# A change to a kernel

A Trainium2 kernel in raw Bass. Each change is traced through the code before it is run; then its result is given, and at the end why.

## The kernel

This version passes the check below. Parts that the changes do not touch are left out, as marked.

~~~python
import itertools
from contextlib import ExitStack
import concourse.bass as bass
from concourse import mybir
ALU = mybir.AluOpType
ACT = mybir.ActivationFunctionType
F32 = mybir.dt.float32
BF16 = mybir.dt.bfloat16
F16 = mybir.dt.float16
I32 = mybir.dt.int32
F8 = mybir.dt.float8e5
U16 = mybir.dt.uint16
AX = mybir.AxisListType.X
P = 128
HALF = 512
LN_EPS = 1e-5
BN_EPS = 1e-5
NORM_EPS = 1e-12
DENSE_ROW = 10.0
FAST_ROUNDS = 4
ROUND = float(2 ** 23)
# ... lines 22 to 28 stand in the diff
        self.NB = self.N // P
        self.T = self.B * self.NB
        self.NH = self.N // HALF
        self.HB = HALF // P
        assert self.D == P and self.B % 2 == 0 and self.N % HALF == 0
def per_pair(engine, B, body):
    if B > 2:
        with engine.Fori(0, B // 2 - 1) as g:
            for parity in range(2):
                body(g * 2 + parity, parity, False)
    for parity in range(2):
        body(B - 2 + parity, parity, parity == 1)
def block_rows(tensor3, b, nb):
    g = tensor3[b] if isinstance(b, int) else tensor3[bass.ds(b, 1)].rearrange("o m n -> (o m) n")
    return g[nb * P:(nb + 1) * P, :]
def graph(tensor3, b):
    if isinstance(b, int):
        return tensor3[b].rearrange("(t p) n -> p t n", p=P)
    return tensor3[bass.ds(b, 1)].rearrange("o (t p) n -> p (o t) n", p=P)
def tiles(tensor, b, nb):
    return tensor[:, bass.ds(b * nb, nb)] if not isinstance(b, int) else tensor[:, b * nb:(b + 1) * nb]
def along_features(col, d):
    return col.unsqueeze(2).to_broadcast([P, col.shape[1], d])
def along_tiles(row, t):
    return row.unsqueeze(1).to_broadcast([P, t, row.shape[1]])
def norm_buffers(sb, sem, tag, NB, D, sink=F32):
    return dict(stat=sb(f"{tag}_stat", [P, 6, NB], F32), junk=None if sink is None else sb(f"{tag}_junk", [P, NB, D], sink),
                mean_ready=sem(f"{tag}_mean_ready"), std_ready=sem(f"{tag}_std_ready"), scale_ready=sem(f"{tag}_scale_ready"),
                passed=sem(f"{tag}_passed"))
# ... lines 58 to 68 left out
def norm_root(nc, act, K, x, w, b, D):
# ... lines 70 to 72 left out
    act.sem_inc(w["passed"], 1)
# ... lines 74 to 77 left out
def norm_apply(nc, act, x, out, w, b, done):
    s = w["stat"]
    act.wait_ge(w["scale_ready"], b + 1)
    act.sem_inc(w["passed"], 1)
# ... lines 82 to 84 left out
class GraphStream:
    def __init__(self, z, sb, sem, sources):
        self.B, self.NB, self.sources, self.stage = z.B, z.NB, sources, 0
        self.buffers = [sb(f"adjT{i}", [P, z.NB, z.N], F32) for i in range(2)]
        self.loaded = [sem(f"loaded{i}") for i in range(2)]
    def load(self, sp, source, b, par):
        hb = self.NB // 2
        for c in range(2):
            sp.dma_start(self.buffers[par][:, c * hb:(c + 1) * hb, :],
                         graph(source, b)[:, c * hb:(c + 1) * hb, :]).then_inc(self.loaded[par], 16)
    def wait_loaded(self, engine, b, par):
        engine.wait_ge(self.loaded[par], (b - par) * 16 + (32 + self.stage * self.B * 16))
    def sync_program(self, sp, used, issued):
        if self.stage == 0:
            for b in range(2):
                self.load(sp, self.sources[0], b, b)
        def body(b, par, last):
            more = not (isinstance(b, int) and b >= self.B - 2)
            if more or self.stage + 1 < len(self.sources):
                sp.wait_ge(used, b + 1)
                sp.sem_inc(issued, 1)
                self.load(sp, self.sources[self.stage + (0 if more else 1)], b + 2 if more else par, par)
        per_pair(sp, self.B, body)
# ... lines 108 to 119 left out
    def sb(self, name, shape, dt):
        return self.stack.enter_context(self.nc.sbuf_tensor(f"{self.tag}_{name}", shape, dt))
    def ps(self, name, shape, dt=F32):
        return self.stack.enter_context(self.nc.psum_tensor(f"{self.tag}_{name}", shape, dt))
    def sem(self, name):
        self.sems.append(self.nc.alloc_semaphore(f"{self.tag}_{name}"))
        return self.sems[-1]
def load_constants(nc, A, K, queue, done):
    vecs = [(A["L0_gnn_W_b"], V_WB), (A["L1_gnn_b1"], V_B1), (A["L1_gnn_b2"], V_B2), (A["L1_gnn_b3"], V_B3),
            (A["L1_gnn_bl"], V_BL), (A["L1_gnn_g1"], V_G1), (A["L1_gnn_g2"], V_G2), (A["L1_gnn_g3"], V_G3),
            (A["L1_gnn_be1"], V_E1), (A["L1_gnn_be2"], V_E2), (A["L1_gnn_be3"], V_E3), (A["L2_gnn_bias"], V_BIAS2)]
    weights = [("Wr0", A["L1_gnn_Wr1"]), ("Wr1", A["L1_gnn_Wr2"]), ("Wr2", A["L1_gnn_Wr3"]),
               ("Wx0", A["L1_gnn_Wx1"]), ("Wx1", A["L1_gnn_Wx2"]), ("Wx2", A["L1_gnn_Wx3"]),
               ("W2", A["L2_gnn_weight"]), ("U", A["L3_gnn_U"])]
# ... lines 134 to 137 left out
    queue.dma_start(K["Wl"][:], A["L1_gnn_Wl"].rearrange("(t p) e -> p t e", p=P)).then_inc(done, 16)
    return 16 * (len(vecs) + len(weights) + 1)
def attention_phase(nc, z, A, K):
    B, N, NB, D, T = z.B, z.N, z.NB, z.D, z.T
    W, PITCH = D + 2, D + 8
    CB = 2
    NC = NB // CB
    NA = 3
    order = [(i + 1) % B for i in range(B)]
    with Scope(nc, "att") as s:
        adjT = [s.sb("adjT0", [P, NB, N], F32), K["keepadj"]]
# ... lines 149 to 153 left out
        G = [s.sb(f"G{i}", [P, NB], F32) for i in range(2)]
# ... lines 155 to 170 left out
        chunk_loaded = [[s.sem(f"chunk_loaded{i}_{c}") for c in range(NC)] for i in range(2)]
# ... lines 172 to 177 left out
        sums_ready, sums_done, adj_used, bits_ready, columns_ready = (s.sem(n) for n in (
            "sums_ready", "sums_done", "adj_used", "bits_ready", "columns_ready"))
# ... lines 180 to 184 left out
        with nc.Block() as block:
            @block.sync
            def _(sp):
                def load_x(i):
                    sp.dma_start(x_rows(i), graph(A["x"], order[i])).then_inc(x_loaded, 16)
                    if i > 0:
                        return
                    sp.wait_ge(x_loaded, 16)
                def load_adjacency(i, c):
                    sl = slice(c * CB, (c + 1) * CB)
                    sp.dma_start(adjT[i % 2][:, sl, :], graph(A["adj_cols"], order[i])[:, sl, :])\
                        .then_inc(chunk_loaded[i % 2][c], 16)
                load_x(0)
                for i in range(2):
                    for c in range(NC):
# ... lines 200 to 202 left out
                sp.dma_start(maski[:], A["nodemask"].rearrange("b (t p) -> (b t) p", p=P)).then_inc(mask_loaded, 16)
                load_constants(nc, A, K, sp, rest_loaded)
                for i in range(2, B):
                    sp.wait_ge(adj_used, i - 1)
                    for c in range(NC):
                        sp.wait_ge(bits_ready, (i - 2) * NC + c + 1)
                        sp.wait_ge(columns_ready, (i - 2) * NC + c + 1)
                        load_adjacency(i, c)
                sp.wait_ge(rest_loaded, n_rest)
            @block.gpsimd
            def _(pool):
# ... lines 214 to 227 left out
                def products(i):
# ... lines 229 to 231 left out
                    for k in range(2):
                        last = p.tensor_tensor(prod[:, k], h[i % 2][:], along_tiles(K["av"][:, k, :], NB), ALU.mult)
                        pool.drain()
                    pool.sem_inc(prod_ready, 1)
                def right_hand_side(i):
                    pool.wait_ge(exp_ready, i + 1)
                    if i >= 2:
                        pool.wait_ge(adj_used, i - 1)
# ... lines 240 to 267 left out
            def _(pe):
# ... lines 269 to 276 left out
                def attention(i):
                    pe.wait_ge(rhs_ready, i + 1)
                    for c in range(NC):
# ... lines 280 to 290 left out
                    pe.drain().then_inc(adj_used, 1)
# ... lines 292 to 298 left out
            def _(act):
                act.dma_start(Ww[:], A["L0_gnn_W_w"]).then_inc(small_loaded, 16)
                for i in range(2):
                    act.dma_start(acol[:, i:i + 1], A["L0_gnn_a_w"][i * P:(i + 1) * P].rearrange("(p o) -> p o", o=1))\
                        .then_inc(small_loaded, 16)
                act.dma_start(wbcol[:], A["L0_gnn_W_b"].rearrange("(p o) -> p o", o=1)).then_inc(small_loaded, 16)
                act.dma_start(ab[:], A["L0_gnn_a_b"].rearrange("(o d) -> o d", o=1).partition_broadcast(P))\
# ... lines 306 to 311 left out
                def scores(i):
                    act.wait_ge(score_ready, i + 1)
                    nc.scalar.activation(G[i % 2][:], sj[:, 0, :], ACT.Exp, bias=K["ac"][:, 0:1])
                    nc.scalar.activation(E[i % 2][:], sj[:, 1, :], ACT.Exp, bias=K["ac"][:, 1:2]).then_inc(exp_ready, 1)
                def column_sums(i, c):
# ... lines 317 to 322 left out
                    act.sem_inc(columns_ready, 1)
# ... lines 324 to 342 left out
            def _(dve):
# ... lines 344 to 349 left out
                def score_sums(i):
# ... lines 351 to 354 left out
                    dve.sem_inc(prod_used, 1)
                def bits(i, c):
                    dve.wait_ge(chunk_loaded[i % 2][c], 16 * (i // 2 + 1))
                    sl = slice(c * CB, (c + 1) * CB)
                    v.tensor_scalar(K["T8"][:, order[i], sl, :], adjT[i % 2][:, sl, :], 0.0, None, ALU.is_gt, saturate=False).then_inc(bits_ready, 1)
                def finish(i, k):
# ... lines 361 to 365 left out
                    gk = G[i % 2][:, 4 * k:4 * k + 4].rearrange("p (k e) -> p k e", e=2)
# ... lines 367 to 372 left out
                    for e in range(4):
                        xs = K["X"][:, tile + e, :]
                        last = v.scalar_tensor_tensor(xs, a[:, e // 2, e % 2, 0:D], q4[:, 2, e // 2, e % 2:e % 2 + 1], xs,
# ... lines 376 to 393 left out
                v.tensor_copy(K["back8"][:, N - P:N], dstep[:], saturate=False)
                v.tensor_copy(K["fore8"][:, 0:P], dfore[:], saturate=False)
                v.tensor_scalar(K["minus8"][:], K["ident16"][:], -1.0, None, ALU.mult, saturate=False)
                v.tensor_copy(K["ident8"][:], K["ident16"][:], saturate=False)
                v.tensor_copy(K["low8"][:], dlow[:], saturate=False)
                dve.wait_ge(mask_loaded, 16)
                v.tensor_copy(maskf, maski[:]).then_inc(mask_ready, 1)
                for i in range(B):
                    bits(i, 0)
                    bits(i, 1)
# ... lines 404 to 407 left out
                    bits(i, 2)
                    bits(i, 3)
# ... lines 410 to 418 left out
def removal_phase(nc, z, A, K):
    B, N, NB = z.B, z.N, z.NB
# ... lines 421 to 423 left out
    def far_pieces(nb):
        f0 = (nb + 1) * P
        return [(lo, min(lo + HALF, N)) for lo in range(f0, N, HALF)]
    with Scope(nc, "rem") as s:
# ... lines 428 to 433 left out
        dist = [s.sb(f"dist{i}", [P, N], F16) for i in range(TF)]
# ... lines 435 to 460 left out
        with nc.Block() as block:
            @block.tensor
            def _(pe):
# ... lines 464 to 472 left out
                def codes(nb, c):
                    o = take()
                    n0 = nb * P
                    for e in range(2):
                        b = 2 * c + e
                        blocks = list(range(nb + 1, NB)) + [nb]
                        for mb in blocks:
                            k = P if mb == nb else wide(nb)
                            u0 = N - P if mb == nb else N - 2 * P if mb == nb + 1 else 0
# ... lines 482 to 493 left out
                def far_codes(nb, graphs):
                    n0 = nb * P
                    for b in graphs:
                        for lo, hi in far_pieces(nb):
                            o = take()
                            for mb in range(NB - 1, lo // P - 1, -1):
                                top = min(hi, (mb + 1) * P)
                                u0 = lo - mb * P + N - P
# ... lines 502 to 518 left out
                def lost(nb, spans, par, hits, n, done):
                    i = nb % 2
                    pe.wait_ge(par, n)
                    for h in spans:
                        sl = slice(h * P, (h + 1) * P)
                        for b in range(B):
                            t.matmul(pk[:, h, b:b + 1], final[i][:, b, sl], ev[:, b:b + 1], start=(h == 0 and b == 0), stop=False,
                                     skip_group_check=True)
                            add(pk[:, h, b:b + 1], entry[i][:, b, sl], sp_[:, b:b + 1])
# ... lines 528 to 578 left out
            def _(act):
# ... lines 580 to 612 left out
                def current(nb, graphs):
                    for b in graphs:
                        for lo, hi in far_pieces(nb):
                            o = take()
                            a.activation(T8[:, b, nb, lo:hi], o[:, 0:hi - lo], ACT.Relu, bias=minus1[:, 0:1], saturate=False)
# ... lines 618 to 647 left out
            def _(dve):
# ... lines 649 to 652 left out
                def parameters(nb, k, ready):
# ... lines 654 to 661 left out
                    v.scalar_tensor_tensor(dn, count, DENSE_ROW, ok, ALU.is_gt, ALU.mult)
# ... lines 663 to 696 left out
                def staying(nb, graphs):
                    n0 = nb * P
                    for b in graphs:
# ... lines 700 to 702 left out
                        if nb < NB - 1:
                            v.tensor_scalar(stay_of(nb, b, n0 + P, N), d[:, P:N - n0].rearrange("p (m n) -> p m n", n=P),
                                            column("kd", nb, b), None, ALU.not_equal, saturate=False)
                        diag = T8[:, b, nb, n0:n0 + P]
                        v.scalar_tensor_tensor(diag, d[:, 0:P], column("kd", nb, b), diag, ALU.not_equal, ALU.mult,
                                               saturate=False)\
# ... lines 709 to 752 left out
def keep_phase(nc, z, A, K, scratch):
    B, N, NB, NH, HB = z.B, z.N, z.NB, z.NH, z.HB
# ... lines 755 to 758 left out
    NC, CB = NB // 2, 2
    NP, NW = len(pieces), NB * NH
    T8 = K["T8"]
    with Scope(nc, "keep") as s:
        adjT = [K["keepadj"], s.sb("adjT1", [P, NB, N], F32)]
        low = [s.sb(f"low{i}", [P, low0[NB]], BF16) for i in range(2)]
        dist = [s.sb(f"dist{i}", [P, HALF], F16) for i in range(NR)]
        keptsum = s.sb("keptsum", [P, N], F32)
# ... lines 767 to 769 left out
        chunk_loaded = [[s.sem(f"chunk_loaded{i}_{c}") for c in range(NC)] for i in range(2)]
# ... lines 771 to 773 left out
        stored = [s.sem(f"stored{c}") for c in range(NC)]
        with nc.Block() as block:
            @block.sync
            def _(sp):
                def load_adjacency(b, c):
                    sl = slice(c * CB, (c + 1) * CB)
                    sp.dma_start(adjT[b % 2][:, sl, :], graph(A["adj_cols"], b)[:, sl, :]).then_inc(chunk_loaded[b % 2][c], 16)
                for c in range(NC):
                    load_adjacency(1, c)
                for b in range(B):
                    for c in range(NC):
                        sl = slice(c * CB, (c + 1) * CB)
                        sp.wait_ge(masked, b * NW + (c + 1) * CB * NH)
                        sp.dma_start(graph(scratch["keptT"], b)[:, sl, :], adjT[b % 2][:, sl, :]).then_inc(stored[c], 16)
                    if b + 2 < B:
                        for c in range(NC):
                            sp.wait_ge(stored[c], b * 16 + 16)
                            sp.wait_ge(summed, b * (NB - 1) + (c + 1) * CB - 1)
                            load_adjacency(b + 2, c)
                for c in range(NC):
                    sp.wait_ge(stored[c], 16 * B)
            @block.tensor
            def _(pe):
# ... lines 797 to 833 left out
                for b in range(B):
# ... lines 835 to 840 left out
                    pe.sem_inc(low_turned, 1)
# ... lines 842 to 859 left out
            def _(dve):
# ... lines 861 to 872 left out
                for b in range(B):
                    a = adjT[b % 2]
                    for pb in range(NB):
# ... lines 876 to 879 left out
                        for hf in range(NH):
                            n = b * NW + pb * NH + hf
                            sl = slice(hf * HALF, (hf + 1) * HALF)
                            dve.wait_ge(mask_ready, n + 1)
                            v.scalar_tensor_tensor(a[:, pb, sl], pmask[n % NM][:], -0.5, a[:, pb, sl], ALU.is_lt, ALU.mult)
# ... lines 885 to 896 left out
def sage_phase(nc, z, A, K, stream, layer):
    B, N, NB, NH, HB, D = z.B, z.N, z.NB, z.NH, z.HB, z.D
    first = layer == 0
    with Scope(nc, f"sage{layer}") as s:
        adjT = stream.buffers
        h = [s.sb(f"h{i}", [P, NB, D], F32) for i in range(2)]
        hT = s.sb("hT", [P, N], F32)
        aggT = s.sb("aggT", [P, N], F32)
# ... lines 905 to 916 left out
        agg = s.ps("agg", [P, N])
        tp = s.ps("tp", [P, N])
        o1 = s.ps("o1", [P, NB, D])
        o2 = s.ps("o2", [P, NB, D])
        sem = {n: s.sem(n) for n in (
            "adj_used", "issued", "h_ready", "tp_ready", "hT_ready", "agg_half", "aggT_half", "o1_ready", "o2_ready", "y_ready",
            "ones_ready", "passed", "y_read", "o_read", "out_ready", "w_ready", "len_ready", "r_ready", "tot_ready", "totals", "bn_var", "bn_std")}
        r = K["r"]
        with nc.Block() as block:
            @block.sync
            def _(sp):
                stream.sync_program(sp, sem["adj_used"], sem["issued"])
            @block.tensor
            def _(pe):
                t = nc.tensor
                def body(b, par, last):
                    pe.wait_ge(sem["h_ready"], b + 1)
                    for ib in range(NB):
                        mm = t.transpose(tp[:, ib * P:(ib + 1) * P], h[par][:, ib, :], K["ident"][:])
                    mm.then_inc(sem["tp_ready"], 1)
                    stream.wait_loaded(pe, b, par)
                    for hf in range(NH):
                        for jb in range(NB):
                            mm = t.matmul(agg[:, hf * HALF:(hf + 1) * HALF], h[par][:, jb, :],
                                          adjT[par][:, jb, hf * HALF:(hf + 1) * HALF], start=(jb == 0), stop=(jb == NB - 1))
                        mm.then_inc(sem["agg_half"], 1)
                    pe.drain().then_inc(sem["adj_used"], 1)
                    pe.wait_ge(sem["hT_ready"], b + 1)
                    pe.wait_ge(sem["o_read"], b + 1)
                    if not first:
                        for ib in range(NB):
                            mm = t.matmul(o1[:, ib, :], hT[:, ib * P:(ib + 1) * P], K["Wl"][:, layer - 1, :], start=True, stop=True)
                        mm.then_inc(sem["y_ready"], 1)
                    for ib in range(NB):
                        mm = t.matmul(o2[:, ib, :], hT[:, ib * P:(ib + 1) * P], K[f"Wx{layer}"][:], start=True, stop=True)
                    mm.then_inc(sem["o2_ready"], 1)
                    if not first:
                        pe.wait_ge(sem["y_read"], b + 1)
                    for hf in range(NH):
                        pe.wait_ge(sem["aggT_half"], b * NH + hf + 1)
                        for ib in range(hf * HB, (hf + 1) * HB):
                            mm = t.matmul(o1[:, ib, :], aggT[:, ib * P:(ib + 1) * P], K[f"Wr{layer}"][:], start=True, stop=True)
                    mm.then_inc(sem["o1_ready"], 1)
                per_pair(pe, B, body)
# ... lines 961 to 964 left out
            def _(act):
                def x_tile(b):
                    return lambda t: K["X"][:, bass.ds(b * NB + t, 1)].rearrange("p o d -> p (o d)")
                def body(b, par, last):
                    act.wait_ge(sem["tp_ready"], b + 1)
                    nc.scalar.activation(hT[:], tp[:], ACT.Copy).then_inc(sem["hT_ready"], 1)
                    if first and not last:
                        norm_apply(nc, act, x_tile(b + 1), h[1 - par][:], w, b + 1, sem["h_ready"])
                        if not (isinstance(b, int) and b + 2 >= B):
                            norm_root(nc, act, K, x_tile(b + 2), w, b + 2, D)
                    for hf in range(NH):
                        act.wait_ge(sem["agg_half"], b * NH + hf + 1)
                        sl = slice(hf * HALF, (hf + 1) * HALF)
                        nc.scalar.activation(aggT[:, sl], agg[:, sl], ACT.Copy).then_inc(sem["aggT_half"], 1)
                    act.drain()
                    act.wait_ge(sem["out_ready"], b + 1)
                    for ib in range(NB):
                        nc.scalar.activation(junk[:, ib, :], o[:, ib, :], ACT.Square, accum_out=nrm[:, 0, ib:ib + 1])
                    act.drain()
                    nc.scalar.activation(nrm[:, 1, :], nrm[:, 0, :], ACT.Sqrt).then_inc(sem["len_ready"], 1)
                    act.wait_ge(sem["w_ready"], b + 1)
                    act.sem_inc(sem["passed"], 1)
                    for ib in range(NB):
                        last_r = nc.scalar.activation(r[:, bass.ds(b * NB + ib, 1)].rearrange("p o d -> p (o d)"), o[:, ib, :],
                                                      ACT.Relu, scale=nrm[:, 4, ib:ib + 1])
                    last_r.then_inc(sem["r_ready"], 1)
# ... lines 991 to 994 left out
                per_pair(act, B, body)
# ... lines 996 to 1001 left out
            def _(dve):
                v = nc.vector
                dve.sem_inc(sem["o_read"], 1)
# ... lines 1005 to 1045 left out
                def body(b, par, last):
                    if first:
                        if not (isinstance(b, int) and b + 2 >= B):
                            prepare(b + 2, par)
                    elif not last:
                        prepare(b + 1, 1 - par)
                    finish(b, par)
                    batch_sums(b)
                per_pair(dve, B, body)
# ... lines 1055 to 1058 left out
                n_all = float(B * N)
# ... lines 1060 to 1062 left out
                v.tensor_tensor(mv[:, 2, :], mv[:, 0, :], mv[:, 0, :], ALU.mult)
                dve.drain()
                v.tensor_tensor(mv[:, 1, :], mv[:, 1, :], mv[:, 2, :], ALU.subtract)
                dve.drain()
                v.tensor_scalar(mv[:, 1, :], mv[:, 1, :], BN_EPS, None, ALU.add).then_inc(sem["bn_var"], 1)
                dve.wait_ge(sem["bn_std"], 1)
                v.reciprocal(mv[:, 3, :], mv[:, 2, :])
                dve.drain()
                v.tensor_tensor(K["bnscale"], mv[:, 3, :], K["vec"][:, V_G1 + layer, :], ALU.mult)
                dve.drain()
                v.tensor_tensor(mv[:, 1, :], mv[:, 0, :], K["bnscale"], ALU.mult)
                dve.drain()
                v.tensor_tensor(K["bnshift"], K["vec"][:, V_E1 + layer, :], mv[:, 1, :], ALU.subtract)
def gcn_phase(nc, z, A, K, stream):
    B, N, NB, NH, HB, D = z.B, z.N, z.NB, z.NH, z.HB, z.D
    with Scope(nc, "gcn") as s:
        adjT = stream.buffers
        h = s.sb("h", [P, NB, D], F32)
        hT = s.sb("hT", [P, N], F32)
        h3 = s.sb("h3", [P, NB, D], F32)
        t1 = s.sb("t1", [P, NB, D], F32)
        t3 = s.sb("t3", [P, NB, D], F32)
        y = s.sb("y", [P, 4, D], F32)
# ... lines 1086 to 1093 stand in the diff
        w["junk"] = K["vec"][:, V_WB:V_B3 + 1, :].rearrange("p a d -> p (a d)").bitcast(BF16).rearrange("p (t d) -> p t d", d=D)
        tp = s.ps("tp", [P, N])
        pr = [s.ps(f"pr{i}", [P, NB, D]) for i in range(2)]
        acc = [s.ps(f"acc{i}", [P, 4, D]) for i in range(2)]
        sem = {n: s.sem(n) for n in (
            "adj_used", "issued", "h3_ready", "h_ready", "tp_ready", "hT_ready", "pr_ready", "sup_ready", "sums_ready",
            "sums_read", "deg_ready", "dinv_ready", "bl_added", "bias_added", "passed")}
        QB = NB // 4
        assert QB == 2
# ... lines 1103 to 1109 stand in the diff
                def turn(b, k):
                    pe.wait_ge(sem["h_ready" if k else "h3_ready"], b + 1)
                    for ib in range(NB):
                        mm = t.transpose(tp[:, ib * P:(ib + 1) * P], (h if k else h3)[:, ib, :], K["ident"][:])
                    mm.then_inc(sem["tp_ready"], 1)
                def project(b, k):
                    pe.wait_ge(sem["hT_ready"], b * 2 + k + 1)
                    for ib in range(NB):
                        mm = t.matmul(pr[k][:, ib, :], hT[:, ib * P:(ib + 1) * P], K["W2"][:] if k else K["Wl"][:, 2, :],
                                      start=True, stop=True)
                    mm.then_inc(sem["pr_ready"], 1)
                def sums(par, ibs):
                    for ib in ibs:
                        for jb in range(NB):
                            mm = t.matmul(acc[ib // 4][:, ib % 4, :], adjT[par][:, jb, ib * P:(ib + 1) * P],
                                          sup[par][:, jb, :], start=(jb == 0), stop=(jb == NB - 1))
                    return mm
                for k in range(2):
                    turn(0, k)
                    project(0, k)
                turn(1, 0)
                def body(b, par, last):
                    if not last:
                        project(b + 1, 0)
                    pe.wait_ge(sem["sup_ready"], b + 1)
                    stream.wait_loaded(pe, b, par)
                    pe.wait_ge(sem["sums_read"], b * QB + 1)
                    sums(par, range(0, 4)).then_inc(sem["sums_ready"], 1)
                    pe.wait_ge(sem["sums_read"], b * QB + 2)
                    sums(par, range(4, 6))
                    if not last:
                        turn(b + 1, 1)
                    sums(par, range(6, 8)).then_inc(sem["sums_ready"], 1)
                    pe.drain().then_inc(sem["adj_used"], 1)
                    if not last:
                        project(b + 1, 1)
                        if not (isinstance(b, int) and b + 2 >= B):
                            turn(b + 2, 0)
                per_pair(pe, B, body)
            @block.scalar
            def _(act):
# ... lines 1151 to 1155 left out
                    def x(t):
                        return K["X"][:, bass.ds(b * NB + t, 1)].rearrange("p o d -> p (o d)")
                    norm_root(nc, act, K, x, w, b, D)
                    norm_apply(nc, act, x, h[:], w, b, sem["h_ready"])
                    act.wait_ge(sem["tp_ready"], b * 2 + 2)
                    nc.scalar.activation(hT[:], tp[:], ACT.Copy).then_inc(sem["hT_ready"], 1)
                def body(b, par, last):
                    if not last:
                        prepare(b + 1)
                prepare(0)
                per_pair(act, B, body)
            @block.gpsimd
            def _(pool):
                g = nc.gpsimd
                def prepare(b):
                    x = tiles(K["X"], b, NB)
                    cols = bass.ds(b * NB, NB)
                    g.tensor_tensor(t3[:], tiles(K["r"], b, NB), along_tiles(K["bnscale"], NB), ALU.mult)
                    pool.drain()
                    g.tensor_tensor(h3[:], t3[:], along_tiles(K["bnshift"], NB), ALU.add)
                    pool.drain().then_inc(sem["h3_ready"], 1)
                    g.tensor_tensor(t3[:], along_tiles(K["vec"][:, V_BL, :], NB), along_features(K["mask"][:, cols], D), ALU.mult)
# ... lines 1178 to 1205 stand in the diff
                dve.sem_inc(sem["sums_read"], 2)
                v.tensor_scalar(dw[:, 0, :], K["rowsum"][:], 1.0, None, ALU.add)
                dve.drain()
                v.tensor_scalar(dw[:, 2, :], dw[:, 0, :], 0.0, None, ALU.is_equal)
                dve.drain()
                v.tensor_tensor(dw[:, 0, :], dw[:, 0, :], dw[:, 2, :], ALU.add)
                dve.drain()
                v.reciprocal(dw[:, 1, :], dw[:, 0, :]).then_inc(sem["deg_ready"], 1)
                v.tensor_scalar(dw[:, 2, :], dw[:, 2, :], -1.0, 1.0, ALU.mult, ALU.add)
                dve.wait_ge(sem["dinv_ready"], 1)
                dve.drain()
                v.tensor_tensor(dinv[:], dinv[:], dw[:, 2, :], ALU.mult)
                dve.drain()
                def normalise(b):
                    x = tiles(K["X"], b, NB)
                    cols = bass.ds(b * NB, NB)
                    dve.wait_ge(sem["pr_ready"], b * 2 + 1)
                    v.tensor_tensor(t1[:], pr[0][:], along_features(K["mask2"][:, cols], D), ALU.mult)
                    dve.drain()
                    dve.wait_ge(sem["bl_added"], b + 1)
                    v.tensor_tensor(x, x, t1[:], ALU.add)
                    dve.drain()
                    norm_mean(nc, dve, x, w)
                    norm_scale(nc, dve, w, b)
                def support(b, par):
                    dve.wait_ge(sem["pr_ready"], b * 2 + 2)
                    v.tensor_tensor(sup[par][:], pr[1][:], along_features(dinv[:, bass.ds(b * NB, NB)], D), ALU.mult)
# ... lines 1233 to 1240 stand in the diff
                        dve.wait_ge(sem["sums_ready"], b * QB + k + 1)
                        cols = bass.ds(b * NB + 4 * k, 4)
                        xs = K["X"][:, cols]
                        v.tensor_tensor(y[:], acc[k][:], sup[par][:, 4 * k:4 * k + 4, :], ALU.add)
                        dve.drain().then_inc(sem["sums_read"], 1)
                        v.tensor_tensor(y[:], y[:], along_features(dinv[:, cols], D), ALU.mult)
                        dve.drain()
                        if k == 0:
                            dve.wait_ge(sem["bias_added"], b + 1)
                        v.tensor_tensor(xs, xs, y[:], ALU.add)
                        dve.drain()
                normalise(0)
                support(0, 0)
                def body(b, par, last):
                    row_compare(b, 0)
                    if not last:
                        normalise(b + 1)
                    for k in range(1, PER):
                        row_compare(b, k)
                    finish(b, par)
                    if not last:
                        support(b + 1, 1 - par)
                for b in range(B):
# ... lines 1264 to 1273 stand in the diff
        aggT = s.sb("aggT", [P, N], F32)
        y = s.sb("y", [P, NB, D], F32)
        res = [s.sb(f"res{i}", [P, NB, D], F32) for i in range(2)]
        rcol = s.sb("rcol", [P, z.T], F32)
        w = norm_buffers(s.sb, s.sem, "n", NB, D)
        agg = [s.ps(f"agg{i}", [P, N]) for i in range(2)]
        pr = s.ps("pr", [P, NB, D])
        sem = {n: s.sem(n) for n in (
            "in_used", "issued", "normalised", "h_ready", "agg_half", "aggT_half", "pr_ready", "pr_read", "res_ready", "res_free", "stored")}
        chunk_loaded = [[s.sem(f"chunk_loaded{i}_{c}") for c in range(NC)] for i in range(2)]
        bits_ready = s.sem("bits_ready")
        with nc.Block() as block:
            @block.sync
            def _(sp):
                def load(b, par, c):
                    sl = slice(c * 2, c * 2 + 2)
                    sp.dma_start(rows[par][:, sl, :], graph(A["adj_rows"], b)[:, sl, :]).then_inc(chunk_loaded[par][c], 16)
                for b in range(G, B):
                    for c in range(NC):
                        if b >= G + 2:
                            sp.wait_ge(bits_ready, (b - 2 - G) * NC + c + 1)
                        load(b, b % 2, c)
            @block.gpsimd
            def _(pool):
                pool.sem_inc(sem["res_free"], 2)
                def body(b, par, last):
                    pool.wait_ge(sem["res_ready"], b + 1)
                    pool.dma_start(graph(out, b), res[par][:]).then_inc(sem["stored"], 16)
                    pool.wait_ge(sem["stored"], b * 16 + 16)
                    pool.sem_inc(sem["res_free"], 1)
                per_pair(pool, B, body)
            @block.tensor
            def _(pe):
                t = nc.tensor
                def body(b, par, last):
# ... lines 1309 to 1315 stand in the diff
                            for q in range(3):
                                mm = t.matmul(agg[par][:, sl], parts[par][:, q, jb, :], bits[:, jb, sl],
                                              start=(jb == 0 and q == 0), stop=(jb == NB - 1 and q == 2))
                        mm.then_inc(sem["agg_half"], 1)
                    pe.drain().then_inc(sem["in_used"], 1)
                    pe.wait_ge(sem["pr_read"], b + 1)
                    for hf in range(NH):
                        pe.wait_ge(sem["aggT_half"], b * NH + hf + 1)
                        for ib in range(hf * HB, (hf + 1) * HB):
                            mm = t.matmul(pr[:, ib, :], aggT[:, ib * P:(ib + 1) * P], K["U"][:], start=True, stop=True)
                    mm.then_inc(sem["pr_ready"], 1)
                for b in range(B):
                    body(b, b % 2, b == B - 1)
            @block.scalar
            def _(act):
                def x_tile(b):
                    return lambda t: K["X"][:, bass.ds(b * NB + t, 1)].rearrange("p o d -> p (o d)")
                for b in range(2):
                    norm_root(nc, act, K, x_tile(b), w, b, D)
                    norm_apply(nc, act, x_tile(b), h[:], w, b, sem["normalised"])
                def body(b, par, last):
                    for hf in range(NH):
                        act.wait_ge(sem["agg_half"], b * NH + hf + 1)
                        sl = slice(hf * HALF, (hf + 1) * HALF)
                        act.wait_ge(sem["pr_read"], b + 1)
                        nc.scalar.activation(aggT[:, sl], agg[par][:, sl], ACT.Copy).then_inc(sem["aggT_half"], 1)
                    if not (isinstance(b, int) and b + 2 >= B):
                        norm_root(nc, act, K, x_tile(b + 2), w, b + 2, D)
                        norm_apply(nc, act, x_tile(b + 2), h[:], w, b + 2, sem["normalised"])
                per_pair(act, B, body)
            @block.vector
            def _(dve):
                v = nc.vector
                dve.sem_inc(sem["pr_read"], 1)
                v.reciprocal(rcol[:], K["colsum"][:])
                def split(b, par):
                    pt = parts[par]
                    dve.wait_ge(sem["normalised"], b + 1)
                    v.tensor_copy(pt[:, 0], h[:])
                    dve.drain()
                    v.tensor_tensor(rest[:], h[:], pt[:, 0], ALU.subtract)
                    dve.drain()
                    v.tensor_copy(pt[:, 1], rest[:])
                    dve.drain()
# ... lines 1360 to 1371 stand in the diff
                    dve.wait_ge(sem["pr_ready"], b + 1)
                    v.tensor_tensor(y[:], pr[:], along_features(rcol[:, cols], D), ALU.mult)
                    dve.drain().then_inc(sem["pr_read"], 1)
                    dve.wait_ge(sem["res_free"], b + 1)
                    v.scalar_tensor_tensor(res[par][:], y[:], 0.0, tiles(K["X"], b, NB), ALU.max, ALU.add)\
                        .then_inc(sem["res_ready"], 1)
                    dve.drain()
                norm_mean(nc, dve, tiles(K["X"], 0, NB), w)
                norm_scale(nc, dve, w, 0)
                split(0, 0)
                norm_mean(nc, dve, tiles(K["X"], 1, NB), w)
                norm_scale(nc, dve, w, 1)
# ... lines 1384 to 1391 stand in the diff
                    finish(b, par)
                    if two_ahead:
                        norm_scale(nc, dve, w, b + 2)
                for b in range(B):
                    body(b, b % 2, b == B - 1)
def build_program(nc, A, out):
    z = Shapes(A["x"], A["adj_rows"])
    B, N, D, T = z.B, z.N, z.D, z.T
    scratch = {"keptT": nc.dram_tensor("keptT", (B, N, N), F32, kind="Internal").ap()}
    with ExitStack() as ctx:
        K = {}
        def resident(name, shape, dt=F32, stack=ctx):
            K[name] = stack.enter_context(nc.sbuf_tensor(f"k_{name}", shape, dt))
        resident("X", [P, T, D])
        for n in ("Wr0", "Wr1", "Wr2", "Wx0", "Wx1", "Wx2", "W2", "U", "ident"):
            resident(n, [P, P])
        resident("Wl", [P, 3, D])
        resident("vec", [P, NVEC, D])
        resident("av", [P, 2, D])
        resident("ac", [P, 2])
        resident("onescol", [P, 2])
        resident("eps", [P, 1])
        for n in ("mask", "mask2", "maskok", "rowsum", "colsum", "rdeg", "kb", "kd"):
# ... lines 1415 to 1419 left out
        with ExitStack() as front:
            resident("ones8", [P, 4], F8, front)
            resident("minus8", [P, P], F8, front)
            resident("ident8", [P, P], F8, front)
            resident("low8", [P, P], F8, front)
            resident("back8", [P, N], F8, front)
            resident("fore8", [P, N], F8, front)
            resident("T8", [P, B, z.NB, N], F8, front)
            resident("keepadj", [P, z.NB, N], F32, front)
            attention_phase(nc, z, A, K)
            removal_phase(nc, z, A, K)
            keep_phase(nc, z, A, K, scratch)
        resident("rowbits", [P, ROW_GRAPHS, z.NB, N], F8)
        with ExitStack() as middle:
            resident("r", [P, T, D], F32, middle)
            with Scope(nc, "stream") as s:
                stream = GraphStream(z, s.sb, s.sem, [scratch["keptT"]] * 3 + [A["adj_cols"]])
                for layer in range(3):
                    sage_phase(nc, z, A, K, stream, layer)
                    stream.stage += 1
                gcn_phase(nc, z, A, K, stream)
        maxdeg_phase(nc, z, A, K, out)
# ... lines 1442 to 1444 left out
def kernel(**inputs):
# ... lines 1446 to 1450 left out
    arrays = {"x": _np.ascontiguousarray(inputs["x"]), "nodemask": _np.ascontiguousarray(inputs["nodemask"]),
              "adj_rows": _np.ascontiguousarray(inputs["adj"]),
              "adj_cols": _np.ascontiguousarray(_np.asarray(inputs["adj"]).transpose(0, 2, 1))}
# ... lines 1454 to 1457 left out
    A, feed = {}, {}
    for name, a in arrays.items():
        A[name] = nc.dram_tensor(f"in_{name}", a.shape, _mybir.dt.from_np(a.dtype), kind="ExternalInput").ap()
        feed[f"in_{name}"] = a
    out = nc.dram_tensor("out_x", arrays["x"].shape, F32, kind="ExternalOutput").ap()
    build_program(nc, A, out)
    r = _run(nc, [feed], core_ids=[0])
    return r.results[0]["out_x"]
~~~

## The check

Each version is built for the chip and then run in the instruction-level simulator with its race detector on. The run must end, and the outputs must be finite and agree with the reference within bounds. A version can fail by a data race, a semaphore race, a deadlock, NaN or inf, wrong values, a read of memory that it has not written, or a refusal by the build. The simulator fills memory that was never written with NaN and refuses most reads of bytes that still belong to an earlier tile. The race detector takes semaphore waits and drains, with what follows from them, as order. Queue order serves between TensorE's matmuls and transposes, except in the row-tile case below; on another engine it does not order a compute instruction's write after an earlier compute instruction's read, whatever the distance. It also counts as data races, when nothing orders them, two engines on one PSUM bank and 32-partition quadrant, reads included; two matmuls from different row tiles of one tiling mode into one bank and quadrant; and two Pool instructions in which different Q7 cores both read or both write the same 16 partitions, the cores being counted from each operand's start partition. A wait on an engine's compute instruction covers its earlier compute instructions. Most reads of SBUF or PSUM bytes last written under another tensor's name are refused, padding included.

## Change 1, to the kernel above

~~~diff
--- before.py
+++ after.py
@@ -22,7 +22,7 @@
 (V_WB, V_B1, V_B2, V_B3, V_BL, V_G1, V_G2, V_G3, V_E1, V_E2, V_E3, V_BIAS2) = range(12)
 NVEC = 12
 FLAG_MAX = 0x43000000
-ROW_GRAPHS = 3
+ROW_GRAPHS = 2
 class Shapes:
     def __init__(self, x, adj):
         self.B, self.N, self.D = x.shape
@@ -1086,8 +1086,9 @@
         sup = [s.sb(f"sup{i}", [P, NB, D], F32) for i in range(2)]
         dinv = s.sb("dinv", [P, z.T], F32)
         dw = s.sb("dw", [P, 3, z.T], F32)
-        rowf = [s.sb(f"rowf{i}", [P, N], F32) for i in range(2)]
-        row_loaded = [s.sem(f"row_loaded{i}") for i in range(2)]
+        NF = 3
+        rowf = [s.sb(f"rowf{i}", [P, N], F32) for i in range(NF)]
+        row_loaded = [s.sem(f"row_loaded{i}") for i in range(NF)]
         row_bits = s.sem("row_bits")
         PER = ROW_GRAPHS * NB // B
         w = norm_buffers(s.sb, s.sem, "n", NB, D, None)
@@ -1103,7 +1104,19 @@
         with nc.Block() as block:
             @block.sync
             def _(sp):
-                stream.sync_program(sp, sem["adj_used"], sem["issued"])
+                def load_row(q):
+                    if q >= NF:
+                        sp.wait_ge(row_bits, q - NF + 1)
+                    sp.dma_start(rowf[q % NF][:], block_rows(A["adj_rows"], q // NB, q % NB)).then_inc(row_loaded[q % NF], 16)
+                for q in range(NF):
+                    load_row(q)
+                for b in range(B):
+                    if b + 2 < B:
+                        sp.wait_ge(sem["adj_used"], b + 1)
+                        stream.load(sp, A["adj_cols"], b + 2, b % 2)
+                    for q in range(b * PER + NF, b * PER + PER + NF):
+                        if q < ROW_GRAPHS * NB:
+                            load_row(q)
             @block.tensor
             def _(pe):
                 t = nc.tensor
@@ -1178,28 +1191,18 @@
                     pool.drain()
                     g.tensor_tensor(x, x, t3[:], ALU.add)
                     pool.drain().then_inc(sem["bl_added"], 1)
-                def load_row(q):
-                    if q >= 2:
-                        pool.wait_ge(row_bits, q - 1)
-                    pool.dma_start(rowf[q % 2][:], block_rows(A["adj_rows"], q // NB, q % NB)).then_inc(row_loaded[q % 2], 16)
-                load_row(0)
-                load_row(1)
                 prepare(0)
                 def body(b, par, last):
-                    ahead = range(b * PER + 2, min(b * PER + PER + 2, ROW_GRAPHS * NB))
-                    for q in ahead[:1]:
-                        load_row(q)
                     if not last:
                         pool.wait_ge(sem["tp_ready"], b * 2 + 1)
+                        pool.sem_inc(sem["passed"], 1)
                         prepare(b + 1)
-                    for q in ahead[1:]:
-                        load_row(q)
                     pool.wait_ge(sem["h_ready"], b + 1)
+                    pool.sem_inc(sem["passed"], 1)
                     x = tiles(K["X"], b, NB)
                     g.tensor_tensor(x, x, along_tiles(K["vec"][:, V_BIAS2, :], NB), ALU.add)
                     pool.drain().then_inc(sem["bias_added"], 1)
-                for b in range(B):
-                    body(b, b % 2, b == B - 1)
+                per_pair(pool, B, body)
             @block.vector
             def _(dve):
                 v = nc.vector
@@ -1233,8 +1236,8 @@
                     dve.drain().then_inc(sem["sup_ready"], 1)
                 def row_compare(b, k):
                     q = b * PER + k
-                    dve.wait_ge(row_loaded[q % 2], 16 * (q // 2 + 1))
-                    v.tensor_scalar(K["rowbits"][:, q // NB, q % NB, :], rowf[q % 2][:], 0.0, None, ALU.is_gt, saturate=False)\
+                    dve.wait_ge(row_loaded[q % NF], 16 * (q // NF + 1))
+                    v.tensor_scalar(K["rowbits"][:, q // NB, q % NB, :], rowf[q % NF][:], 0.0, None, ALU.is_gt, saturate=False)\
                         .then_inc(row_bits, 1)
                 def finish(b, par):
                     for k in range(QB):
@@ -1264,10 +1267,10 @@
                     body(b, b % 2, b == B - 1)
 def maxdeg_phase(nc, z, A, K, out):
     B, N, NB, NH, HB, D = z.B, z.N, z.NB, z.NH, z.HB, z.D
-    NC, G = NB // 2, ROW_GRAPHS
+    NC, G, NBIN = NB // 2, ROW_GRAPHS, 3
     with Scope(nc, "l3") as s:
         rows = [s.sb(f"rows{i}", [P, NB, N], F32) for i in range(2)]
-        rowbin = [s.sb(f"rowbin{i}", [P, NB, N], F8) for i in range(2)]
+        rowbin = [s.sb(f"rowbin{i}", [P, NB, N], F8) for i in range(NBIN)]
         h = s.sb("h", [P, NB, D], F32)
         rest = s.sb("rest", [P, NB, D], F32)
         parts = [s.sb(f"parts{i}", [P, 3, NB, D], BF16) for i in range(2)]
@@ -1309,7 +1312,7 @@
                     pe.wait_ge(sem["h_ready"], b + 1)
                     if b >= G:
                         pe.wait_ge(bits_ready, (b - G) * NC + NC)
-                    bits = rowbin[par][:] if b >= G else K["rowbits"][:, b]
+                    bits = rowbin[b % NBIN][:] if b >= G else K["rowbits"][:, b]
                     for hf in range(NH):
                         sl = slice(hf * HALF, (hf + 1) * HALF)
                         for jb in range(NB):
@@ -1360,12 +1363,12 @@
                     v.tensor_tensor(pt[:, 2], rest[:], pt[:, 1], ALU.subtract).then_inc(sem["h_ready"], 1)
                     dve.drain()
                 def row_bits(b, par):
-                    if b >= G + 2:
-                        dve.wait_ge(sem["in_used"], b - 1)
+                    if b >= G + NBIN:
+                        dve.wait_ge(sem["in_used"], b - NBIN + 1)
                     for c in range(NC):
                         dve.wait_ge(chunk_loaded[par][c], 16 * ((b - G) // 2 + 1))
                         sl = slice(c * 2, c * 2 + 2)
-                        v.tensor_scalar(rowbin[par][:, sl, :], rows[par][:, sl, :], 0.0, None, ALU.is_gt, saturate=False)\
+                        v.tensor_scalar(rowbin[b % NBIN][:, sl, :], rows[par][:, sl, :], 0.0, None, ALU.is_gt, saturate=False)\
                             .then_inc(bits_ready, 1)
                 def finish(b, par):
                     cols = bass.ds(b * NB, NB)
@@ -1384,8 +1387,8 @@
                 def body(b, par, last):
                     if not last:
                         split(b + 1, 1 - par)
-                        if b + 1 >= G:
-                            row_bits(b + 1, 1 - par)
+                    if G <= b + 2 < B:
+                        row_bits(b + 2, par)
                     two_ahead = not (isinstance(b, int) and b + 2 >= B)
                     if two_ahead:
                         norm_mean(nc, dve, tiles(K["X"], b + 2, NB), w)
~~~

### Trace

1. The diff, hunk by hunk.
 - ROW_GRAPHS goes from 3 to 2, which touches K["rowbits"], PER and G.
 - gcn buffers: rowf and row_loaded go from 2 to NF = 3.
 - gcn sync: `stream.sync_program` is replaced by an unrolled loop that loads rows and adj_cols. It uses adj_used, row_bits, row_loaded and the stream's loaded. `issued` is no longer incremented.
 - gcn Pool: the row loads go, two `sem_inc(sem["passed"], 1)` come in, and the loop becomes per_pair.
 - row_compare indexes modulo NF.
 - maxdeg: NBIN = 3 rowbin buffers, with PE reading `rowbin[b % NBIN]`. row_bits waits on in_used with a new count and runs two graphs ahead.

2. Shapes. `assert QB == 2` gives NB = 8 and N = 1024, so NC = 4. B is not printed. K["X"] takes 4 KiB per graph and T8 takes 8 KiB per graph, and both must fit with two 32 KiB adjacency buffers, so B = 8 is the natural value. PER was then 24/8 = 3 and is now 16/8 = 2, both exact.

3. Space. rowbits shrinks from 24 KiB to 16 KiB. In gcn rowf grows by 4 KiB, a net -4 KiB. In maxdeg rowbin grows from 16 to 24 KiB, a net 0. No phase grows.

4. Is every part of rowbits written before maxdeg reads it? row_compare covers q = 2b + k for b = 0..7 and k = 0..1, so 0..15. `q // NB` is 0 or 1. PE reads `K["rowbits"][:, b]` only for b < G = 2. Both graphs are fully written, in an earlier Block.

5. Row slots. `load_row(q)` for q >= 3 waits `row_bits, q - NF + 1`.
 - q = 3 waits 1, which is compare 0, the reader of slot 0.
 - q = 8 waits 6, which is compare 5, the reader of slot 2.
 - q = 15 waits 13, which is compare 12, the reader of slot 0.
 DVE waits `16 * (q // NF + 1)`: 16 at q = 2, 32 at q = 3, 96 at q = 15. Could two DMAs on one semaphore be in flight together? Compare q-3 waited for the full count of load q-3, and its increment gates load q, so no. The Trainium skill's DMA page warns that only the full count means landed, and the full count is what each wait uses.

6. Adjacency loads in gcn. For b = 0..5 SP waits `adj_used, b + 1`, then loads graph b+2 into buffer b % 2. adj_used comes from `pe.drain().then_inc`, after all sums of graph b. Stage is 3, so graphs 0 and 1 were loaded from sources[3] by the last sage layer. wait_loaded asks (b - par)*16 + 32 + 3*8*16. Each load adds 32 per parity, and a stage puts 4 loads (128 = B*16) on each parity. At b = 2 the target is 384 + 64 = 448, reached by the load of graph 2. Counts agree. An integer b is legal in `graph`.

7. Does SP's serial order deadlock? SP at b = 0 waits adj_used 1, loads graph 2, then rows 3 and 4 (row_bits 1 and 2). At b = 1 it waits adj_used 2, loads graph 3, then rows 5 and 6.
 - DVE body 0 compares rows 0 and 1, both preloaded, with normalise(1) between. finish(0) waits for PE's sums of graph 0, which need sup_ready 1, the preloaded adjacency and the two initial sums_read.
 - PE's turn(1,1) sits inside those sums and needs h_ready 2. That comes from normalise(1), which stands before compare 1.
 - DVE body 1 compares row 2 (preloaded) and row 3. Row 3 needs adj_used 1, which PE gives after its sums of graph 0 without further DVE work.
 - Middle trip, DVE body 4: row 8 is issued in SP's b = 2 and row 9 in b = 3. Row 9 sits behind adj_used 4, that is PE's sums of graph 3, which finish(3) has already awaited but for the closing drain.
 - Last: rows 13 and 14 go out at SP's b = 5, row 15 at b = 6 with no adj wait. Body 7 needs 14 and 15.
 - The other direction: loading graph b+3 waits for compare 2b+1, in DVE body b before finish(b). That needs no later adjacency. No cycle.

8. Do the removed increments and waits starve anyone? No printed wait uses "issued". Lines 1151 to 1155 are left out but sit in the scalar program. Pool's old row_bits waits only guarded rowf. Pool's remaining writes are ordered separately, among them h3 by `tp_ready, b * 2 + 1`, where turns count turn(b,0) as 2b+1; t3 is Pool's own, with drains; the bias add to x by h_ready, after norm_apply has read x.

9. Pool's per_pair. Trips 0..5 run in Fori with g*2 + parity, then 6 and 7 as integers, with last only at 7. prepare(b + 1) reaches graphs 1..7, with graph 0 before. `tiles` takes the bass.ds path for an expression and the mask columns use bass.ds already. Do the waits before dynamic operands look like those elsewhere? norm_apply and sage put `sem_inc(passed)` between such a wait and the dynamic instruction, and both new Pool waits do so too. Nobody printed waits on sem["passed"], so extra increments are harmless. The operands remain SBUF on all 128 partitions from partition 0, so each Q7 core keeps its own partitions, and drains still separate dependent steps.

10. maxdeg loads with G = 2. SP loads graph 2 into rows[0] and graph 3 into rows[1] at once. Graph 4 chunk c waits bits_ready c + 1, which is graph 2's chunk c. Graph 7 waits (7-2-2)*4 + c + 1 = 13 + c, which is graph 5's chunk. DVE's wait `16 * ((b - G) // 2 + 1)` is 16 for graphs 2 and 3, 32 for 4 and 5, 48 for 6 and 7. All match.

11. row_bits two ahead. Body b calls `row_bits(b + 2, par)` for b = 0..5, covering graphs 2..7, and (b+2) % 2 equals par. Slots are 2,0,1,2,0,1. Is a slot overwritten under PE? From b = 5 on the wait is in_used b - 2. Graph 5 waits 3, so PE has finished graph 2, slot 2's old user. Graph 7 waits 5, so graph 4 is finished. in_used follows a PE drain and counts graphs 0 and 1 too. PE waits bits_ready (b - 2)*4 + 4: 4 for graph 2, 24 for graph 7, and DVE gives 24 in total.

12. Deadlock in maxdeg. row_bits(5) runs in DVE body 3, after finish(2) awaited pr_ready 3, which PE issues after in_used 3. The same holds for 6 and 7. row_bits(4) in body 2 waits for loads gated by bits_ready 1..4, given in body 0. norm_mean and norm_scale keep their order around finish.

13. Weighing. No fault is found. The riskiest accesses are DVE's early write of `rowbin[b % NBIN]` beside PE's reads, closed by `dve.wait_ge(sem["in_used"], b - NBIN + 1)`, and SP's single queue of adjacency and rows, which step 7 finds acyclic. The residual risk is Pool's dynamic loop and omitted lines. The forecast is a pass.

Verdict before the run: it passes the check (chance of passing: 88 in 100).

### Result

The version passed the check. It also gave the right result on a Trainium2 chip.

## Why change 1 passed

A near version deadlocked:

~~~text
DeadlockException: Deadlock detected!
simulate(): machine quiescent with 7 timeline(s) still parked — deadlock:
  The program has branches, so an instruction said to be still to come may never run.
  Core 0: DVE is stuck at I-14180 (TensorScalarPtr, kernel.py:1239): gcn_row_loaded0 (Sem102) is 80 and must be >= 96. Everything found on this core that adds to it has run; SP I-13052 (DMACopy, kernel.py:1110) is the last in program order.
[cut]
~~~

From that version to this one:

~~~diff
--- before.py
+++ after.py
@@ -1111,7 +1111,8 @@
                 for q in range(NF):
                     load_row(q)
-                for b in range(B - 2):
-                    sp.wait_ge(sem["adj_used"], b + 1)
-                    stream.load(sp, A["adj_cols"], b + 2, b % 2)
+                for b in range(B):
+                    if b + 2 < B:
+                        sp.wait_ge(sem["adj_used"], b + 1)
+                        stream.load(sp, A["adj_cols"], b + 2, b % 2)
                     for q in range(b * PER + NF, b * PER + PER + NF):
                         if q < ROW_GRAPHS * NB:
~~~

The place most likely to break was SP's row loop in the gcn phase. Sixteen rows are needed (`ROW_GRAPHS * NB`), three are preloaded, and trip b adds rows 2b+3 and 2b+4. With `for b in range(B)` and B = 8, trip 5 issues rows 13 and 14, and trip 6 issues row 15. The inner `if b + 2 < B:` limits only the adjacency load, and `if q < ROW_GRAPHS * NB:` stops the rows at 15.

The near version's run shows what this prevents. With `for b in range(B - 2)` the trips end at b = 5, so row 15 is never issued. Slot 0 then gets rows 0, 3, 6, 9 and 12, which is 5 × 16 = 80. The DVE's compare of row 15 waits for `16 * (q // NF + 1)` = 96. The message gives exactly this: gcn_row_loaded0 is 80, must be >= 96, and everything found that adds to it has run.

The deciding rule comes from the code and the message: each count that is waited for on a semaphore that DMAs raise needs the issued DMAs that add up to it. SP's order also has no cycle, as step 7 traces in both directions: row 9, for one, is behind adj_used 4, and that needs only sums that `finish(3)` has already awaited, apart from the closing drain.

The trace in hindsight. The forecast was right. Step 7 decided it: its last trip finds "row 15 at b = 6 with no adj wait", the very load that the near version lacks, and step 5 gives the 96 it must reach. Step 2 took B = 8 as "the natural value" without a printed shape; the near message supports it, since 80 on slot 0 fits 15 issued rows, and B = 4 would give 64. Step 8 touches omitted scalar lines, and step 9 reasons about the builder from the pattern of `sem_inc(passed)` after waits. The pass settles these doubts for the check, and the chip run gives the right result there too.

To carry over. When loads for two streams share one issuing loop, count the last trip of each stream on its own: a bound that suits one may drop the other's final load, so compare the increments issued per slot with the last wait.
